# A change to a kernel

A Trainium2 kernel in raw Bass. Each change is traced through the code before it is run; then its result is given, and at the end why.

## The inputs

From the reference program:

~~~python
kernel_name = 'mk_conv_attn_hybrid_d2_conv_nhwc384_r4_0fae6f'
~~~

The reference program's inputs, by name, type and shape:

~~~text
x: float32 [8, 32, 32, 96]
L0_conv_qkv_w: float32 [96, 288]
L0_conv_qkv_b: float32 [288]
L0_conv_proj_w: float32 [96, 96]
L0_conv_proj_b: float32 [96]
L0_conv_rel_pos_h: float32 [63, 16]
L0_conv_rel_pos_w: float32 [63, 16]
L1_attn_w_attn: float32 [96, 288]
L1_attn_w_proj: float32 [96, 96]
L1_ffn_gate_w: float32 [96, 4]
L1_ffn_gate_b: float32 [4]
L1_ffn_w1: float32 [4, 96, 384]
L1_ffn_b1: float32 [4, 384]
L1_ffn_w2: float32 [4, 384, 96]
L1_ffn_b2: float32 [4, 96]
~~~

## The kernel

This version passes the check below. Parts that the changes do not touch are left out, as marked.

~~~python
from contextlib import ExitStack
import concourse.bass as bass
from concourse import mybir
F32 = mybir.dt.float32
F32R = mybir.dt.float32r
BF16 = mybir.dt.bfloat16
ALU = mybir.AluOpType
ACT = mybir.ActivationFunctionType
AX = mybir.AxisListType.X
B, HS, WS, C = 8, 32, 32, 96
T = HS * WS
NH, HD = 6, 16
P = 128
NT = T // P
HALF = 512
NC = T // HALF
PAIRS = NH // 2
NE, HID = 4, 384
HJ = HID // P
# ... lines 20 to 22 left out
WIN = 2 * HS - 1
GN_EPS, LN_EPS, GATE_EPS = 1e-5, 1e-5, 1e-9
REL_STEP = 4
REL_FILLS = HS // (2 * REL_STEP)
ATT_FILLS = NH * NT
# ... lines 28 to 30 left out
STAGES = ("p_gn", "p_qkv0", "gn", "attn1", "p_rel", "lead", "turn", "last_turn", "attn0", "qkv0", "attn0b", "norm", "mix")
LEAD = 6
QKV_AT = 2 * NT + 2
def max_cols(layer, t, kc):
    return max(0, min(HALF, (t + 1) * P - kc * HALF)) if layer else HALF
def max_steps(layer, heads):
    return [(h, t, kc) for h in heads for t in range(NT) for kc in range(NC) if max_cols(layer, t, kc)]
MAX_STEPS = {"attn0": max_steps(0, range(2, NH)), "attn1": max_steps(1, range(2, NH)), "lead": max_steps(0, range(2))}
PER_PAIR = [len(MAX_STEPS[s]) // (PAIRS - 1) for s in ("attn0", "attn1")]
# ... lines 40 to 50 stand in the diff
    if stage == "last_turn":
        return kind == "last"
    if stage in ("gn", "qkv0", "rel"):
        return kind in ("first", "second", "body")
    if stage in ("attn1", "turn", "norm", "a"):
        return kind != "first"
    return kind != "last"
# ... lines 58 to 64 stand in the diff
    return [x for x in steps(stage, kind) if x[0] in ("up", "max", "tmax", "res", "tr", "qk", "val", "val0")]
def by_act(what):
    return what[0] in ("up", "tr", "tmax", "val", "val0")
_ATT = {"attn0": 1, "attn1": 1}
_PROJ = {"norm": 1, "next_mix": 1}
_DEN = {"turn": 1, "next_mix": 1}
_GN = {"p_gn": 1, "gn": 1}
_QKV0 = {"p_qkv0": 1, "qkv0": 1}
_LEVELS = {"p_qkv0": 2, "qkv0": 2, "next_mix": 2}
_NORMS = {**_GN, **_PROJ}
INCS = {
    "xt_in": {"gn": 16}, "x0_in": {"attn0": 16}, "out_done": {"a": 16},
    "gstat": _GN, "xnt_gn": _GN,
    "var_ready": _NORMS, "ln_var": _NORMS, "rs0": _NORMS,
    "t_full": {"p_qkv0": 4, "attn1": ATT_FILLS, "attn0": QKV_AT, "qkv0": 2,
               "attn0b": ATT_FILLS - QKV_AT, "rel": 2, "a": NE * HJ, "next_mix": 7 + 2 * NT},
    "s_full": {**{s: len(m) for s, m in MAX_STEPS.items()}, "norm": 4, "a": 2 * NE},
    "m_full": {"attn1": PAIRS - 1, "lead": 1, "attn0": PAIRS - 1, "a": 1},
    "gsum_full": _GN, "gsum_free": _GN,
    "y_full": {"a": NE},
    "o_free": {s: PAIRS for s in _ATT},
# ... lines 86 to 92 stand in the diff
    "rel_lead": {"p_rel": 4 * REL_FILLS, "rel": 4 * REL_FILLS},
    "rowmax": {"attn1": PAIRS - 1, "lead": 1, "attn0": PAIRS - 1},
    "negmax_in": {"attn1": 16 * (PAIRS - 1), "lead": 16, "attn0": 16 * (PAIRS - 1), "next_mix": 16},
    "p_used": {s: ATT_FILLS for s in _ATT},
# ... lines 97 to 101 left out
    "dve_chain": {"p_gn": 8, "gn": 8, "last_turn": 2, "norm": 8, "a": 12, "next_mix": 10},
# ... lines 103 to 105 left out
INCS["ta_free"] = {"p_qkv0": 2, "rel": 2, "a": NE * HJ, "next_mix": 4}
INCS["r_free"] = {"qkv0": 2}
INCS["t_free"] |= {"p_qkv0": 2, "qkv0": 0, "rel": 0, "a": 0, "next_mix": 3 + 2 * NT}
START = 2
def kind_of(it):
# ... lines 111 to 116 stand in the diff
        return sum(table.get(p, 0) for p in parts(kind))
    return table.get(stage, 0) if there(stage, kind) else 0
def before(sem, stage, kind):
    return sum(incs(sem, s, kind) for s in STAGES[:STAGES.index(stage)])
def total(sem, kind):
    return before(sem, "mix", kind) + incs(sem, "mix", kind)
PER = {s: total(s, "body") for s in INCS}
def upto(sem, it, stage, n):
    kind = kind_of(it)
    here = START + before(sem, stage, kind) + n
    if it is None:
        return here
    here += total(sem, "first")
    if kind == "second":
        return here
    if kind == "last":
        return here + total(sem, "second") + (B - 3) * PER[sem] + total(sem, "pre")
    return it * PER[sem] + (total(sem, "second") - PER[sem] + here)
def att_t(layer, n):
    return ("attn0b", n - QKV_AT) if layer == 0 and n >= QKV_AT else (f"attn{layer}", n)
def att_m(layer, p):
    return ("attn1", p - 1) if layer else ("attn0", p - 1) if p else ("lead", 0)
def next_layer0(it):
    return kind_of(it) in ("first", "second", "body")
def next_lead(it):
    return kind_of(it) != "last"
# ... lines 143 to 148 left out
def build(nc, x_tok, x_t, consts, hots, masks, w_qkv0, b_qkv0, w_p0, b_p0, rel_h, rel_w, w_qkv1, w_p1, gate_w, gate_b,
          w1, b1, w2, b2, out):
    with ExitStack() as ctx:
        def sb(name, shape, dt=F32):
            return ctx.enter_context(nc.sbuf_tensor(name, shape, dt))
        def ps(name, shape):
            return ctx.enter_context(nc.psum_tensor(name, shape, F32))
        sems = {n: ctx.enter_context(nc.semaphore(n)) for n in INCS}
# ... lines 157 to 177 left out
        qr_in = sems["qr_in"]
        ab_in = sems["ab_in"]
        l1_in = sems["l1_in"]
# ... lines 181 to 186 left out
        ta_free = sems["ta_free"]
# ... lines 188 to 196 left out
        t_free, r_free = sems["t_free"], sems["r_free"]
        s_free = sems["s_free"]
        m_free = sems["m_free"]
        y_free = sems["y_free"]
# ... lines 201 to 206 stand in the diff
        ident = cst[:, C_ID:C_ID + P]
        group = cst[0:C, C_GRP:C_GRP + C]
        ident_b = sb("ident_b", [P, P], BF16)
        mask_q = sb("mask_q", [P, P], BF16)
# ... lines 211 to 215 left out
        w2s = sb("w2s", [P, NE * HJ, C])
# ... lines 217 to 225 left out
        xnt = sb("xnt", [C + 1, T])
        xg = sb("xg", [C + 1, T])
        xf = sb("xf", [C + 1, T])
        split = sb("split", [C, 2, 3, T], BF16)
        resid = sb("resid", [C, T])
        qr = sb("qr", [C + 1, NH, T], BF16)
        kr = sb("kr", [C + 1, NH, T], BF16)
        qa = sb("qa", [P, NH, T], BF16)
        ka = sb("ka", [P, NH, T], BF16)
        qb = sb("qb", [C + 1, NH, T], F32R)
        kb = sb("kb", [C + 1, NH, T], F32R)
# ... lines 237 to 245 left out
        au = sb("au", [C, T])
        lb = sb("lb", [C, T])
        il = sb("il", [C, T])
        att = sb("att", [C + 1, T])
        hbuf = probs
        yts = (xg[0:C, :], att[0:C, :])
# ... lines 252 to 261 left out
        psT = ps("psT", [P, 2, T])
# ... lines 263 to 271 left out
        loads = [
            (au[0:2 * HS, :], hots), (probs[:, 0, 0:2 * P], masks), (wqkv[1][:, :], w_qkv1),
            (wp[0][0:C, :], w_p0), (wp[0][C:C + 1, :], b_p0), (wp[1][:, :], w_p1), (gw[0:C, :], gate_w),
            (gw[C:C + 1, :], gate_b),
            (w1s[0:C, :].rearrange("c (e h) -> c e h", e=NE), w1.rearrange("e c h -> c e h")),
            (w1s[C:C + 1, :], b1), (w2s[:, :, :], w2.rearrange("e (j p) c -> p (e j) c", p=P)), (b2s[:, :], b2),
# ... lines 278 to 284 stand in the diff
            for sem in sems.values():
                sp.sem_inc(sem, START)
            sp.dma_start(xg[0:C, :], x_t[0]).then_inc(first_x, 16)
            for dst, src in first_loads:
                sp.dma_start(dst, src).then_inc(first_in, 16)
            for dst, src in loads:
                sp.dma_start(dst, src).then_inc(const_in, 16)
            def fill_slots(dst, src_d, s, slots, heads, done):
                for n, l in enumerate(slots):
                    sp.dma_start(dst[n * HD:(n + 1) * HD, heads, :], src_d[:, s, l, heads]).then_inc(done, 16)
            def gather(it, layer, p):
                sp.wait_ge(o_free, upto("o_free", it, f"attn{layer}", p + 1))
                for hh in range(2):
                    for c in range(NC):
                        h, j = 2 * p + hh, 32 * (2 * hh + c)
                        rows, cols = slice(h * HD, (h + 1) * HD), slice(c * HALF, (c + 1) * HALF)
                        sp.dma_start(au[rows, cols], ot[j:j + HD, p, :]).then_inc(au_in, 16)
                        sp.dma_start(lb[rows, cols], ot[j + HD:j + 2 * HD, p, :]).then_inc(au_in, 16)
            def spill_levels(it, st):
# ... lines 304 to 308 left out
                fill_slots(qr, scr_d, 0, Q_SLOTS, slice(0, NH), qr_in)
            def spill_wide(it, st):
                sp.wait_ge(wide3, upto("wide3", it, st, 1))
                sp.dma_start(scr32[:, 0:2], qb_raw[0:C, 0:2, :]).then_inc(spill_q, 16)
                sp.wait_ge(wide3, upto("wide3", it, st, 2))
# ... lines 314 to 320 stand in the diff
                    rows = slice(64 + n * HD, 64 + (n + 1) * HD)
                    sp.dma_start(qb_raw[rows, heads, :], scr32_d[:, n, heads]).then_inc(ab_in, 16)
                    sp.dma_start(kb_raw[rows, heads, :], scr32_d[:, 3 - n, heads]).then_inc(ab_in, 16)
            def slots1(it):
# ... lines 325 to 329 left out
                sp.wait_ge(rel_full, upto("rel_full", it, "mix", incs("rel_full", "mix", kind_of(it))))
                fill_slots(qr, scr1_d, 0, Q_SLOTS, slice(0, 2), l1_first)
                sp.wait_ge(spill_k, upto("spill_k", it, "mix", 16))
                fill_slots(kr, scr1_d, 1, K_SLOTS, slice(0, 2), l1_first)
                fill_slots(qr, scr1_d, 0, Q_SLOTS, slice(2, NH), l1_in)
                fill_slots(kr, scr1_d, 1, K_SLOTS, slice(2, NH), l1_in)
            def load_x(row):
                sp.dma_start(xg[0:C, :], x_t[row]).then_inc(xt_in, 16)
# ... lines 338 to 342 left out
            def attention0(it, row):
                sp.wait_ge(t_free, upto("t_free", it, "attn0", 0))
                sp.dma_start(x0[:, :, :], x_tok[row]).then_inc(x0_in, 16)
                gather(it, 0, 0)
                if next_layer0(it):
                    spill_levels(it, "qkv0")
# ... lines 349 to 358 stand in the diff
                sp.dma_start(out[row], x2[:, :, :]).then_inc(out_done, 16)
            sp.wait_ge(ta_free, upto("ta_free", None, "p_qkv0", 2))
# ... lines 361 to 368 stand in the diff
            store(0, 0)
            for it in range(1, B - 2):
                attention1(it)
                attention0(it, it + 1)
# ... lines 373 to 381 left out
        def _(pe):
            mm = nc.tensor.matmul
            def take_t(it, stage, n):
                pe.wait_ge(t_free, upto("t_free", it, stage, n - 1))
                return psT[:, t_slot(stage, n), :]
            def take_mixed(it, stage, what):
                all_fills = fills(stage, kind_of(it))
                n = all_fills.index(what)
                until = all_fills[:n - 1] if n >= 2 else []
                act = len([x for x in until if by_act(x)])
                if until and by_act(until[-1]):
                    pe.wait_ge(ta_free, upto("ta_free", it, stage, act))
                else:
                    pe.wait_ge(t_free, upto("t_free", it, stage, len(until) - act))
                return psT[:, t_slot(stage, n), :]
            def qk(layer, o, s):
# ... lines 398 to 402 left out
            def val(layer, o, half):
# ... lines 404 to 432 left out
            def max_scores(it, st, fill):
                h, t, kc = MAX_STEPS[st][fill]
                layer = 1 if st == "attn1" else 0
                n = max_cols(layer, t, kc)
                pe.wait_ge(s_free, upto("s_free", it, st, fill - 1))
                bank = psS[:, s_bank(st, fill), :]
                q, k, rows = ((qa, ka, P), (qr, kr, C))[layer]
                diagonal = layer == 1 and (t + 1) * P <= (kc + 1) * HALF
                last = mm(bank[:, 0:n], q[0:rows, h, t * P:(t + 1) * P], k[0:rows, h, kc * HALF:kc * HALF + n],
                          start=True, stop=not diagonal)
                if diagonal:
                    last = mm(bank[:, n - P:n], ident_b[:, :], mask_q[:, :], start=False, stop=True)
                last.then_inc(s_full, 1)
# ... lines 446 to 451 left out
            def attention(it, layer):
                st, v = f"attn{layer}", vs[layer]
                def scores(p, kt, hh, between):
                    h, q0, ks = 2 * p + hh, q_from(layer, kt), slice(kt * P, (kt + 1) * P)
                    ts, n = att_t(layer, (p * NT + kt) * 2 + hh)
                    if ts == "attn0b" and n < 2 and next_layer0(it):
                        pe.wait_ge(r_free, upto("r_free", it, "qkv0", n + 1))
# ... lines 459 to 461 left out
                    for c in range(NC):
                        a, b = max(q0, c * HALF), (c + 1) * HALF
                        if a < b:
                            if layer == 0:
                                mm(o[:, a:b], ka[:, h, ks], qa[:, h, a:b], start=True, stop=False)
                                last = mm(o[:, a:b], kb[:, h, ks], qb[:, h, a:b], start=False, stop=True)
                            else:
                                last = mm(o[:, a:b], kr[:, h, ks], qr[:, h, a:b], start=True, stop=a != q0)
                                if a == q0:
                                    last = mm(o[:, a:a + P], ident_b[:, :], mask_k[:, :], start=False, stop=True)
                        if c == NC - 1:
                            last.then_inc(t_full, 1)
                        between()
                def values(p, kt):
                    q0 = q_from(layer, kt)
# ... lines 477 to 480 left out
                    for hh in range(2):
                        ts, n = att_t(layer, (p * NT + kt) * 2 + hh)
                        pe.wait_ge(t_free, upto("t_free", it, ts, n + 1))
                        for c in range(NC):
                            a, j = max(q0, c * HALF), 32 * (2 * hh + c)
                            if a >= (c + 1) * HALF:
                                continue
                            end = NT if layer == 0 else (c + 1) * HALF // P
                            last = mm(psO[j:j + 2 * HD, a - c * HALF:HALF], v[:, kt, 2 * p + hh, :],
                                      probs[:, (2 * kt + hh) % 4, a:(c + 1) * HALF], start=kt == 0, stop=kt == end - 1)
# ... lines 491 to 500 stand in the diff
                    ahead = [(st, f) for f in range(p * n + skip, (p + 1) * n)] if p + 1 < PAIRS else []
                    if lead and p:
                        early = range(LEAD_EARLY) if p == 1 else range(LEAD_EARLY, len(MAX_STEPS["lead"]))
                        ahead += [("lead", f) for f in early]
                    points, sent = [0], [0]
                    def between():
                        points[0] += 1
                        until = min(len(ahead), len(ahead) * points[0] // (5 * (NT - 2)))
                        for stage, fill in ahead[sent[0]:until]:
                            if stage == "lead" and fill == 0:
                                pe.wait_ge(ab_in, upto("ab_in", it, "lead", 0))
                            max_scores(it, stage, fill)
# ... lines 513 to 517 left out
                    for kt in range(NT):
# ... lines 519 to 523 left out
                        if kt == 0 and next_q:
                            next_qkv(it, "qkv0")
# ... lines 526 to 537 left out
            def res_norm(it):
                pe.wait_ge(att_ready, upto("att_ready", it, "turn", 1))
                for b in range(NC):
                    pe.wait_ge(s_free, upto("s_free", it, "norm", b - 1))
# ... lines 542 to 546 left out
            def tr_norm(it):
                pe.wait_ge(xn_tok_ready, upto("xn_tok_ready", it, "norm", 1))
                for b in range(NC):
                    pe.wait_ge(s_free, upto("s_free", it, "norm", b + 1))
# ... lines 551 to 554 left out
            def res(it, stage, layer):
                k = C + 1 - layer
                pe.wait_ge(att_ready, upto("att_ready", it, stage, 1))
                o = take_mixed(it, stage, ("res", layer))
                for t in range(NT):
                    a = (t // 4) * HALF + (t % 4) * C
                    last = mm(o[:, a:a + C], att[0:k, t * P:(t + 1) * P], wp[layer][0:k, :], start=True, stop=True)
                last.then_inc(t_full, 1)
            def tr(it, stage, layer):
                pe.wait_ge(xn_tok_ready, upto("xn_tok_ready", it, stage, 1))
                o = take_mixed(it, stage, ("tr", layer))
                for t in range(NT):
                    last = mm(o[0:C, t * P:(t + 1) * P], xn_tok[:, t, :], ident, is_transpose=True, start=True,
                              stop=True)
                last.then_inc(t_full, 1)
            def gate_scores(it):
                pe.wait_ge(s_free, upto("s_free", it, "mix", 0))
                pe.wait_ge(m_free, upto("m_free", it, "mix", 0))
                for t in range(NT):
                    last = mm(psM[:, t * NE:(t + 1) * NE], xf[:, t * P:(t + 1) * P], gw[:, :], start=True, stop=True)
                last.then_inc(m_full, 1)
            def up(it, stage, n):
                if n == 0:
                    pe.wait_ge(s_free, upto("s_free", it, stage, 0))
                o, (x, j) = take_mixed(it, stage, ("up", n)), divmod(n, HJ)
                a = x * HID + j * P
                for c in range(NC):
# ... lines 582 to 595 stand in the diff
                        last.then_inc(s_full, 1)
                    elif c == NC - 1:
                        last.then_inc(h_used, 1)
            def back(it, stage, x):
                i = x
                pe.wait_ge(s_free, upto("s_free", it, stage, 2 * i + 2))
                pe.wait_ge(y_free, upto("y_free", it, stage, i))
                if i == 0:
                    pe.wait_ge(m_free, upto("m_free", it, stage, 1))
                    pe.wait_ge(o_free, upto("o_free", it, stage, 0))
                    pe.wait_ge(rel_free, upto("rel_free", it, stage, incs("rel_free", stage, kind_of(it))))
                for t in range(NT):
                    last = mm(psOM[:, t // 4, (t % 4) * C:(t % 4 + 1) * C], yts[x % 2][:, t * P:(t + 1) * P],
                              ident[0:C, 0:C], is_transpose=True, start=True, stop=True)
                last.then_inc(y_full, 1)
            def first_maxima(it, stage, i):
                o, (h, t) = take_mixed(it, stage, ("max", i)), divmod(i, NT)
                q, k, rows, layer = qr, kr, C, 1
                for c in range(NC):
# ... lines 615 to 618 left out
                    last = mm(o[:, c * HALF:c * HALF + n], q[0:rows, h, t * P:(t + 1) * P],
                              k[0:rows, h, c * HALF:c * HALF + n], start=True, stop=not diagonal)
                    if diagonal:
                        last = mm(o[:, c * HALF + n - P:c * HALF + n], ident_b[:, :], mask_q[:, :], start=False,
                                  stop=True)
                last.then_inc(t_full, 1)
            def mix(it):
                for what, n in steps("mix", kind_of(it)):
                    if what == "gate":
                        gate_scores(it)
                    elif what == "val0":
                        val(0, take_mixed(it, "mix", (what, n)), n)
                    elif what == "rel":
                        if n == 0:
                            pe.wait_ge(qr_in, upto("qr_in", it, "mix", 0))
                            pe.wait_ge(o_free, upto("o_free", it, "mix", 0))
                            pe.wait_ge(gate_max_ready, upto("gate_max_ready", it, "mix", incs("gate_max_ready", "mix", kind_of(it))))
# ... lines 636 to 643 stand in the diff
                        res(it, "mix", n)
                    elif what == "tr":
                        tr(it, "mix", n)
                    elif what == "qk":
                        if n == 0:
                            fs = fills("mix", kind_of(it))
                            written = len([f for f in fs[:fs.index(("tr", 0)) + 1] if by_act(f)])
                            pe.wait_ge(ta_free, upto("ta_free", it, "mix", written))
                        qk(1, take_mixed(it, "mix", ("qk", n)), n)
                    elif what == "val":
                        val(1, take_mixed(it, "mix", ("val", n)), n)
                    elif what == "max":
# ... lines 656 to 658 left out
                    elif what == "tmax":
                        first_rows(it, "mix")
            def first_rows(it, st):
                fs = fills(st, kind_of(it))
                reduced = len([f for f in fs[:fs.index(("max", 2 * NT - 1)) + 1] if not by_act(f)])
# ... lines 664 to 669 stand in the diff
            def next_qkv(it, st):
                pe.wait_ge(xnt_gn, upto("xnt_gn", it, "gn" if st == "qkv0" else "p_gn", 1))
                for s in range(2):
                    qk(0, take_t(it, st, s), s)
                if st == "p_qkv0":
                    for b in range(2):
                        val(0, take_t(it, st, 2 + b), b)
                    pe.wait_ge(ta_free, upto("ta_free", it, st, 2))
            def prologue():
                pe.wait_ge(first_in, 16 * len(first_loads))
                group_means(None, "p_gn")
                pe.wait_ge(ones_set, 1)
                next_qkv(None, "p_qkv0")
                group_means(None, "gn")
                pe.wait_ge(gsum_free, upto("gsum_free", None, "gn", 1))
                pe.wait_ge(const_in, 16 * len(loads))
                pe.wait_ge(setup, n_setup)
                pe.wait_ge(ones_set, n_ones)
# ... lines 688 to 698 stand in the diff
            attention(0, 1)
            attention(0, 0)
            mix(0)
            for it in range(1, B - 2):
                attention(it, 1)
                attention(it, 0)
                mix(it)
            attention(B - 2, 1)
# ... lines 707 to 714 stand in the diff
            o = psOM[j:j + 2 * HS, :, :].rearrange("p b (i r) -> p (b i) r", r=256)[:, :, 0:NH * HS]
            r = slice(REL_STEP * (2 * g + u), REL_STEP * (2 * g + u + 1))
            return ((dst[base:base + HS].rearrange("p h (a b) -> p a h b", b=WS)[:, r],
                     o[0:HS].rearrange("p i (h b) -> p i h b", h=NH)),
                    (dst[base + HS:base + 2 * HS].rearrange("p h (a b) -> p h a b", b=WS)[:, :, :, r],
                     o[HS:2 * HS].rearrange("p i (h a) -> p h a i", h=NH)))
        @block.scalar
        def _(act):
            A = nc.scalar.activation
            def rstd_guess(it, stage, v, lnv, y):
                act.wait_ge(var_ready, upto("var_ready", it, stage, 1))
                A(lnv, v, ACT.Ln).then_inc(ln_var, 1)
                act.wait_ge(ln_var, upto("ln_var", it, stage, 1))
                A(y, lnv, ACT.Exp, scale=-0.5).then_inc(rs0, 1)
            def exp_table():
                nc.scalar.preload_act_table_set("natural_log_exp_and_others")
            def levels_a(it, stage, layer, s):
                n = s if layer == 0 else fills(stage, kind_of(it)).index(("qk", s))
                if s == 0:
                    act.wait_ge(spill_q, upto("spill_q", it, stage, 0))
                    act.wait_ge(spill_k, upto("spill_k", it, stage, 0))
                act.wait_ge(t_full, upto("t_full", it, stage, n + 1))
                A(split[:, s, 0, :], psT[0:C, t_slot(stage, n), :], ACT.Copy, scale=(1.0, SCALE)[s]).then_inc(lvl1, 1)
            def keep_values(it, stage, layer, b):
                n = 2 + b if stage == "p_qkv0" else fills(stage, kind_of(it)).index(("val" if layer else "val0", b))
                act.wait_ge(t_full, upto("t_full", it, stage, n + 1))
                A(vs[layer][:, 4 * b:4 * b + 4, :, 0:HD],
                  psT[:, t_slot(stage, n), 0:4 * C].rearrange("p (t h d) -> p t h d", t=4, h=NH),
                  ACT.Copy).then_inc(ta_free, 1)
            def levels_b(it, stage, layer, s):
                if stage == "qkv0":
                    act.wait_ge(r_free, upto("r_free", it, stage, s + 1))
                else:
                    freed = s + 1
                    if layer == 1:
                        fs = fills(stage, kind_of(it))
                        freed = len([f for f in fs[:fs.index(("qk", s)) + 1] if not by_act(f)])
                    act.wait_ge(t_free, upto("t_free", it, stage, freed))
                A(split[:, s, 1, :], res_of[s][0:C, :], ACT.Copy).then_inc(lvl2, 1)
            def levels_c(it, stage, s):
# ... lines 755 to 757 left out
                A(wide[:, 2 * s + 1, :], split[:, s, 2, :], ACT.Copy).then_inc(wide3, 1)
            def neg_max(it, layer, p):
# ... lines 760 to 762 left out
                A(negm[layer][:, p % 2, :], psM[0:2 * NT, 0:P], ACT.Copy, scale=-1.0).then_inc(m_free, 1)
# ... lines 764 to 767 left out
            def first_negated(it, st):
                fs = fills(st, kind_of(it))
                fill = fs.index(("tmax", 0))
                act.wait_ge(t_full, upto("t_full", it, st, fill + 1))
                act.wait_ge(negmax_in, upto("negmax_in", it, st, 0))
                A(negm[1][:, 0, :], psT[0:2 * NT, t_slot(st, fill), 0:P], ACT.Copy, scale=-1.0).then_inc(ta_free, 1)
                act.wait_ge(ta_free, upto("ta_free", it, st, len([f for f in fs[:fill + 1] if by_act(f)])))
                act.dma_start(qr[C:C + 1, 0:2, :].rearrange("o h (t q) -> o (h t) q", q=P),
                              negm[1][:, 0, :]).then_inc(negmax_in, 16)
            def attention(it, layer):
                st = f"attn{layer}"
                def evacuate(p):
                    if layer == 0 and p == 0 and it is not None:
                        act.wait_ge(att_ready, upto("att_ready", it, "attn0", 0))
                    act.wait_ge(p_used, upto("p_used", it, st, 2 * NT * (p + 1)))
                    act.wait_ge(au_in, upto("au_in", it, st, 0))
                    A(ot[:, p, :], psO, ACT.Copy).then_inc(o_free, 1)
                if layer == 1:
                    exp_table()
                for p in range(PAIRS):
                    next_q = layer == 0 and next_layer0(it)
                    for kt in range(NT):
                        for hh in range(2):
# ... lines 791 to 794 left out
                            q0 = q_from(layer, kt)
                            A(probs[:, n % 4, q0:T], psT[:, t_slot(ts, m), q0:T], ACT.Exp).then_inc(t_free, 1)
# ... lines 797 to 818 left out
            def den(it, stage):
                act.wait_ge(au_in, upto("au_in", it, stage, 0))
                act.wait_ge(lvl3, upto("lvl3", it, stage, 0))
                A(il[:, :], lb[:, :], ACT.Ln).then_inc(lnl, 1)
                act.wait_ge(lnl, upto("lnl", it, stage, 1))
                A(il[:, :], il[:, :], ACT.Exp, scale=-1.0).then_inc(il0, 1)
            def rel_high(it, stage, k):
# ... lines 826 to 831 left out
                A(rows[0], rows[1], ACT.Copy).then_inc(rel_lead, 1)
                A(cols[0], cols[1], ACT.Copy).then_inc(rel_lead, 1)
            def tr(it, stage, layer):
                n = fills(stage, kind_of(it)).index(("tr", layer))
                act.wait_ge(t_full, upto("t_full", it, stage, n + 1))
                A(xnt[0:C, :], psT[0:C, t_slot(stage, n), :], ACT.Copy).then_inc(ta_free, 1)
            def gelu(it, stage, n):
                fill = fills(stage, kind_of(it)).index(("up", n))
# ... lines 840 to 845 left out
                act.wait_ge(t_full, upto("t_full", it, stage, fill + 1))
                A(hbuf[:, n % 4, :], psT[:, t_slot(stage, fill), :], ACT.Gelu).then_inc(ta_free, 1)
            def expert_out(it, stage, x):
                i = x
                act.wait_ge(y_full, upto("y_full", it, stage, max(i - 1, 0)))
                for c in range(NC):
                    act.wait_ge(s_full, upto("s_full", it, stage, 2 * i + c + 1))
                    A(yts[x % 2][:, c * HALF:(c + 1) * HALF], psS[0:C, c, :], ACT.Identity,
                      bias=b2s[:, x:x + 1]).then_inc(s_free, 1)
            def mix(it):
                for what, n in steps("mix", kind_of(it)):
                    if what == "gate":
                        act.wait_ge(gate_max_ready, upto("gate_max_ready", it, "mix", 1))
                        A(g4[:, 1], g4[:, 0], ACT.Exp).then_inc(gate_exp_ready, 1)
                    elif what == "val0":
                        keep_values(it, "mix", 0, n)
                    elif what == "rhi":
                        rel_high(it, "mix", n)
                    elif what == "tmax":
                        first_negated(it, "mix")
                    elif what == "up":
                        gelu(it, "mix", n)
                    elif what == "down" and n % HJ == HJ - 1:
                        expert_out(it, "mix", n // HJ)
                    elif what == "ln":
                        exp_table()
                        den(it, "mix")
                    elif what == "nrm":
                        exp_table()
                        rstd_guess(it, "mix", sm[:, 5, :], sm[:, 6, :], sm[:, 7, :])
                    elif what == "tr":
                        tr(it, "mix", n)
                    elif what == "qk":
                        levels_a(it, "mix", 1, n)
                    elif what == "val":
                        keep_values(it, "mix", 1, n)
                    elif what == "lev":
                        for s in range(2):
# ... lines 884 to 899 stand in the diff
                rel_high(None, "p_rel", k)
            neg_max(None, 0, 0)
            attention(None, 0)
            mix(None)
# ... lines 904 to 914 left out
            den(B - 1, "turn")
# ... lines 916 to 918 left out
        def _(pool):
# ... lines 920 to 924 left out
            def den(it):
# ... lines 926 to 928 left out
                pool.wait_ge(pool_chain, upto("pool_chain", it, "turn", 1))
                g.tensor_tensor(lb[:, :], lb[:, :], il[:, :], ALU.mult).then_inc(pool_chain, 1)
                g.tensor_tensor(att[0:C, :], il[:, :], il[:, :], ALU.add).then_inc(pool_chain, 1)
                pool.wait_ge(pool_chain, upto("pool_chain", it, "turn", 3))
# ... lines 933 to 942 stand in the diff
            level3(0, "qkv0")
            level3(0, "mix")
            for it in range(1, B - 2):
                den(it)
                level3(it, "qkv0")
                level3(it, "mix")
            den(B - 2)
            level3(B - 2, "mix")
        @block.vector
        def _(dve):
            V = nc.vector
            done = [0]
            def ready(ins):
                done[0] += 1
                ins.then_inc(setup, 1)
                dve.wait_ge(setup, done[0])
            def constants():
                dve.wait_ge(const_in, 16 * len(loads))
                dve.wait_ge(first_in, 16 * len(first_loads))
                hot = au[0:2 * HS, :]
                ready(V.tensor_copy(rell[:, :, :], relf[:, :, :]))
                ready(V.scalar_tensor_tensor(out=relr[:, :, :], in0=rell[:, :, :], scalar=cst[0:C, C_S1:C_S1 + 1],
                                             in1=relf[:, :, :], op0=ALU.mult, op1=ALU.add))
                ready(V.tensor_copy(rell[:, :, :], relr[:, :, :]))
                ready(V.scalar_tensor_tensor(out=relt[:, :, :], in0=rell[:, :, :], scalar=cst[0:C, C_S2:C_S2 + 1],
# ... lines 968 to 974 stand in the diff
                for ones in (vs[0][:, :, :, HD:2 * HD], vs[1][:, :, :, HD:2 * HD]):
                    ready(V.memset(ones, 1.0))
                ready(V.memset(mx[0][:, :, :, :], -BIG))
                ready(V.memset(mx[1][:, :, :, :], -BIG))
                while done[0] < n_setup:
                    ready(V.memset(gden[:, 3, :], 1.0))
                assert done[0] == n_setup, done[0]
            count = {}
            def link(it, stage, ins):
                key = (it, stage)
                count[key] = count.get(key, 0) + 1
# ... lines 986 to 993 left out
            def group_stats(it, st):
# ... lines 995 to 998 left out
                for c in range(NC):
                    ins = V.bn_stats(gs6[:, c, :], xg[0:C, c * HALF:(c + 1) * HALF])
# ... lines 1001 to 1020 left out
            def residual(it, stage, layer, s):
# ... lines 1022 to 1025 left out
                V.scalar_tensor_tensor(out=res_of[s][0:C, :], in0=psT[0:C, t_slot(stage, n), :],
                                       scalar=(1.0, SCALE)[s], in1=split[:, s, 0, :], op0=ALU.mult,
                                       op1=ALU.subtract).then_inc(r_free if stage == "qkv0" else t_free, 1)
            def maxima(it, st, fills):
                layer = 1 if st == "attn1" else 0
                for fill in fills:
                    h, t, kc = MAX_STEPS[st][fill]
                    dve.wait_ge(s_full, upto("s_full", it, st, fill + 1))
                    p = h // 2
                    V.reduce_max(mx[layer][:, p % 2, (h % 2) * NT + t, kc:kc + 1],
                                 psS[:, s_bank(st, fill), 0:max_cols(layer, t, kc)], AX).then_inc(s_free, 1)
                    if (fill + 1) % PER_PAIR[layer] == 0:
                        dve.wait_ge(s_free, upto("s_free", it, st, fill + 1))
                        dve.wait_ge(m_full, upto("m_full", it, st, max(p - 1 - layer, 0)))
                        V.tensor_tensor(mrow[:, p % 2, :], mx[layer][:, p % 2, :, 0], mx[layer][:, p % 2, :, 1],
                                        ALU.max).then_inc(rowmax, 1)
            def den(it, st):
# ... lines 1043 to 1048 left out
            def res(it, st, layer):
                old, new = ((x0, x1), (x1, x2))[layer]
                new_b, old_b = (x[:, :, :].rearrange("p (b t) c -> p b (t c)", b=NC) for x in (new, old))
                if layer == 0:
# ... lines 1053 to 1056 left out
                    V.tensor_tensor(new_b, o, old_b, ALU.add).then_inc(t_free, 1)
                    freed = len([f for f in fills(st, kind_of(it))[:n + 1] if not by_act(f)])
                    dve.wait_ge(t_free, upto("t_free", it, st, freed))
                else:
                    dve.wait_ge(out_done, upto("out_done", it, st, 0))
                    for b in range(NC):
                        dve.wait_ge(s_full, upto("s_full", it, st, b + 1))
                        V.tensor_tensor(new_b[:, b], psS[:, b, 0:4 * C], old_b[:, b], ALU.add).then_inc(s_free, 1)
                    dve.wait_ge(s_free, upto("s_free", it, st, 2))
# ... lines 1066 to 1078 left out
            def nrm(it, st, layer):
# ... lines 1080 to 1093 left out
            def gates(it):
# ... lines 1095 to 1116 left out
            def first_maxima(it, st, n):
                fill = fills(st, kind_of(it)).index(("max", n))
# ... lines 1119 to 1121 left out
                dve.wait_ge(t_full, upto("t_full", it, st, fill + 1))
                V.reduce_max(mrow[:, 0, n:n + 1], psT[:, t_slot(st, fill), 0:cols], AX).then_inc(t_free, 1)
            def expert_add(it, stage, x):
# ... lines 1125 to 1127 left out
                for t in range(NT):
                    y = psOM[:, t // 4, (t % 4) * C:(t % 4 + 1) * C]
                    ins = V.scalar_tensor_tensor(out=x2[:, t, :], in0=y, scalar=g4[:, 0, t, x:x + 1],
                                                 in1=x2[:, t, :], op0=ALU.mult, op1=ALU.add)
                ins.then_inc(y_free, 1)
            def norm(it):
                res(it, "norm", 1)
                nrm(it, "norm", 1)
                for b in range(NC):
                    dve.wait_ge(s_full, upto("s_full", it, "norm", 2 + b + 1))
                    V.tensor_copy(xf[0:C, b * HALF:(b + 1) * HALF], psS[0:C, b, :]).then_inc(s_free, 1)
            def rel_low(it, stage, k):
                g, u = divmod(k, 2)
                views = zip(rel_views(qa, 64, g, u), rel_views(qb, 0, g, u))
                for i, (lead, rest) in enumerate(views):
                    dve.wait_ge(rel_lead, upto("rel_lead", it, stage, 2 * k + i + 1))
                    ins = V.tensor_tensor(rest[0], rest[1], lead[0], ALU.subtract)
                ins.then_inc(rel_free, 1)
            def mix(it):
                st = "mix"
                for what, n in steps(st, kind_of(it)):
                    if what == "gate":
                        gate_max(it)
                    elif what == "gates":
                        gates(it)
                        dve.wait_ge(m_free, upto("m_free", it, st, 1))
                    elif what == "rlo":
                        rel_low(it, st, n)
                    elif what == "back":
                        expert_add(it, st, n)
                    elif what == "den":
                        den(it, st)
                    elif what == "res":
                        res(it, st, n)
                    elif what == "nrm":
                        nrm(it, st, n)
                    elif what == "qk":
                        residual(it, st, 1, n)
                    elif what == "lev":
                        dve.wait_ge(lvl2, upto("lvl2", it, st, 2))
                        V.tensor_tensor(split[:, 1, 2, :], res_of[1][0:C, :], split[:, 1, 1, :],
# ... lines 1169 to 1177 stand in the diff
                    group_var(it, "gn")
                    maxima(it, "attn1", range(per + 6, per + 22))
                    group_norm(it, "gn")
                    maxima(it, "attn1", range(per + 22, 2 * per))
                else:
                    maxima(it, "attn1", range(per, 2 * per))
                if next_lead(it):
                    maxima(it, "lead", range(len(MAX_STEPS["lead"])))
            def attention0(it):
                per = PER_PAIR[0]
                if next_layer0(it):
                    ahead = per + per * 5 // (5 * (NT - 2))
                    maxima(it, "attn0", range(ahead))
                    for s in range(2):
                        residual(it, "qkv0", 0, s)
                    maxima(it, "attn0", range(ahead, 2 * per))
                else:
                    maxima(it, "attn0", range(2 * per))
# ... lines 1196 to 1198 left out
            for s in range(2):
                residual(None, "p_qkv0", 0, s)
# ... lines 1201 to 1276 left out
~~~

## The check

Each version is built for the chip and then run in the instruction-level simulator with its race detector on. The run must end, and the outputs must be finite and agree with the reference within bounds. A version can fail by a data race, a semaphore race, a deadlock, NaN or inf, wrong values, a read of memory that it has not written, or a refusal by the build. The simulator fills memory that was never written with NaN and refuses most reads of bytes that still belong to an earlier tile. The race detector takes semaphore waits and drains, with what follows from them, as order. Queue order serves between TensorE's matmuls and transposes, except in the row-tile case below; on another engine it does not order a compute instruction's write after an earlier compute instruction's read, whatever the distance. It also counts as data races, when nothing orders them, two engines on one PSUM bank and 32-partition quadrant, reads included; two matmuls from different row tiles of one tiling mode into one bank and quadrant; and two Pool instructions in which different Q7 cores both read or both write the same 16 partitions, the cores being counted from each operand's start partition. A wait on an engine's compute instruction covers its earlier compute instructions. Most reads of SBUF or PSUM bytes last written under another tensor's name are refused, padding included.

## Change 1, to the kernel above

~~~diff
--- before.py
+++ after.py
@@ -40,11 +40,11 @@
 LEAD_EARLY = 8
 MAXES = [("max", i) for i in range(2 * NT)]
 def seq(text):
-    names = {"u": "up", "d": "down", "b": "back", "m": "max", "R": "rel", "H": "rhi", "L": "rlo", "v": "val0", "V": "val", "q": "qk"}
-    return [(names.get(w.rstrip("0123456789"), w.rstrip("0123456789")), int(w.lstrip("abcdefghijklmnopqrstuvwxyzRHLV") or 0))
+    names = {"u": "up", "D": "downa", "d": "down", "b": "back", "m": "max", "R": "rel", "H": "rhi", "L": "rlo", "v": "val0", "V": "val", "q": "qk"}
+    return [(names.get(w.rstrip("0123456789"), w.rstrip("0123456789")), int(w.lstrip("abcdefghijklmnopqrstuvwxyzDRHLV") or 0))
             for w in text.split()]
-MIX = seq("gate gates u0 u1 R0 d0 H0 L0 H1 L1 v0 u2 d1 v1 ln den R1 u3 d2 u4 H2 L2 u5 res H3 d3 nrm L3 u6 d4 d5 tr R2 H4 L4 q0 q1 lev V0 "
-          "d6 V1 H5 L5 u7 u8 R3 d7 H6 L6 H7 L7 u9 b0 d8 b1 u10 m0 m1 m2 m3 d9 m4 m5 m6 u11 m7 m8 m9 d10 m10 m11 b2 d11 m12 m13 m14 m15 b3 tmax")
+MIX = seq("gate gates u0 u1 R0 d0 H0 L0 H1 L1 v0 u2 d1 v1 ln den R1 u3 d2 u4 H2 L2 u5 res H3 d3 nrm L3 u6 d4 d5 tr R2 H4 L4 q0 q1 lev V0 d6 V1 "
+          "H5 L5 u7 u8 R3 d7 H6 L6 H7 L7 u9 b0 d8 b1 u10 m0 m1 m2 m3 D9 m4 d9 m5 u11 m6 D10 m7 d10 m8 m9 m10 b2 m11 m12 m13 m14 m15 D11 tmax d11 lead1 b3")
 def there(stage, kind):
     if stage in ("p_gn", "p_qkv0", "p_rel"):
         return kind == "first"
@@ -58,7 +58,7 @@
 def parts(kind):
     return [p for p in ("rel", "a", "next_mix") if there(p, kind)]
 def part_of(what):
-    return "a" if what[0] in ("up", "down", "back", "gate", "gates") else "rel" if what[0] in ("rel", "rhi", "rlo", "val0") else "next_mix"
+    return "a" if what[0] in ("up", "down", "downa", "back", "gate", "gates") else "rel" if what[0] in ("rel", "rhi", "rlo", "val0") else "next_mix"
 def steps(stage, kind):
     return [x for x in MIX if part_of(x) in parts(kind)]
 def fills(stage, kind):
@@ -86,7 +86,7 @@
     "lvl1": _LEVELS, "lvl2": _LEVELS, "lvl3": {"p_qkv0": 2, "qkv0": 2, "next_mix": 1},
     "lvl3_k1": {"next_mix": 1}, "wide3": {"p_qkv0": 2, "qkv0": 2},
     "spill_q": {"p_qkv0": 32, "qkv0": 32, "next_mix": 16}, "spill_k": {"p_qkv0": 32, "qkv0": 32, "next_mix": 16},
-    "qr_in": {"p_qkv0": 96, "qkv0": 96}, "ab_in": {"p_qkv0": 384, "qkv0": 384},
+    "qr_in": {"p_qkv0": 96, "qkv0": 96}, "ab_in": {"p_qkv0": 192, "qkv0": 384},
     "l1_in": {"next_mix": 192}, "l1_first": {"next_mix": 192},
     "rel_full": {"p_rel": 2 * REL_FILLS, "rel": 2 * REL_FILLS},
     "rel_free": {"p_rel": 2 * REL_FILLS, "rel": 2 * REL_FILLS},
@@ -111,6 +111,8 @@
     if it is None:
         return "first"
     return "body" if not isinstance(it, int) else {0: "second", B - 2: "pre", B - 1: "last"}.get(it, "body")
+def after(it):
+    return 0 if it is None else it + 1
 def incs(sem, stage, kind):
     table = INCS[sem]
     if stage == "mix":
@@ -201,6 +203,8 @@
         const_in = ctx.enter_context(nc.semaphore("const_in"))
         setup = ctx.enter_context(nc.semaphore("setup"))
         first_in = ctx.enter_context(nc.semaphore("first_in"))
+        hot_set = ctx.enter_context(nc.semaphore("hot_set"))
+        first_heads = ctx.enter_context(nc.semaphore("first_heads"))
         ones_set = ctx.enter_context(nc.semaphore("ones_set"))
         first_x = ctx.enter_context(nc.semaphore("first_x"))
         cst = sb("cst", [P, C_END])
@@ -278,7 +282,7 @@
             (relf[:, 0, :], rel_h), (relf[:, 1, :], rel_w),
         ]
         first_loads = [(cst[:, :], consts), (wqkv[0][0:C, :], w_qkv0), (wqkv[0][C:C + 1, :], b_qkv0)]
-        n_setup, n_ones = 25, 6
+        n_setup, n_ones = 17, 6
         block = ctx.enter_context(nc.Block())
         @block.sync
         def _(sp):
@@ -314,7 +318,7 @@
                 sp.dma_start(scr32[:, 2:4], qb_raw[0:C, 2:4, :]).then_inc(spill_k, 16)
                 sp.wait_ge(spill_q, upto("spill_q", it, st, 32))
                 sp.wait_ge(spill_k, upto("spill_k", it, st, 32))
-            def operands0(heads):
+            def operands0(heads, ab_in):
                 fill_slots(qa, scr_d, 0, Q_SLOTS[:4], heads, ab_in)
                 fill_slots(ka, scr_d, 1, K_SLOTS[:4], heads, ab_in)
                 for n in range(2):
@@ -349,10 +353,10 @@
                 gather(it, 0, 1)
                 if next_layer0(it):
                     spill_wide(it, "qkv0")
-                    operands0(slice(0, 4))
+                    operands0(slice(0, 4), ab_in)
                 gather(it, 0, 2)
                 if next_layer0(it):
-                    operands0(slice(4, NH))
+                    operands0(slice(4, NH), ab_in)
                 slots1(it)
             def store(it, row):
                 sp.wait_ge(y_free, upto("y_free", it, "mix", NE))
@@ -361,8 +365,8 @@
             load_x(1)
             spill_levels(None, "p_qkv0")
             spill_wide(None, "p_qkv0")
-            operands0(slice(0, 4))
-            operands0(slice(4, NH))
+            operands0(slice(0, 2), first_heads)
+            operands0(slice(2, NH), ab_in)
             attention0(None, 0)
             attention1(0)
             attention0(0, 1)
@@ -491,10 +495,6 @@
                         last.then_inc(p_used, 1)
                 n = PER_PAIR[layer]
                 lead = layer == 1 and next_lead(it)
-                if layer == 1:
-                    pe.wait_ge(l1_in, upto("l1_in", it, "attn1", 0))
-                    for fill in range(LEAD):
-                        max_scores(it, st, fill)
                 for p in range(PAIRS):
                     next_q = layer == 0 and p == 1 and next_layer0(it)
                     skip = LEAD if layer == 1 and p == 0 else 0
@@ -582,14 +582,15 @@
                     last = mm(o[:, c * HALF:(c + 1) * HALF], w1s[:, a:a + P], xf[:, c * HALF:(c + 1) * HALF],
                               start=True, stop=True)
                 last.then_inc(t_full, 1)
-            def down(it, stage, n):
+            def down(it, stage, n, halves):
                 x, j = divmod(n, HJ)
-                if j == 0:
-                    pe.wait_ge(s_free, upto("s_free", it, stage, 2 * x))
-                fs = fills(stage, kind_of(it))
-                written = len([f for f in fs[:fs.index(("up", n)) + 1] if by_act(f)])
-                pe.wait_ge(ta_free, upto("ta_free", it, stage, written))
-                for c in range(NC):
+                if halves[0] == 0:
+                    if j == 0:
+                        pe.wait_ge(s_free, upto("s_free", it, stage, 2 * x))
+                    fs = fills(stage, kind_of(it))
+                    written = len([f for f in fs[:fs.index(("up", n)) + 1] if by_act(f)])
+                    pe.wait_ge(ta_free, upto("ta_free", it, stage, written))
+                for c in halves:
                     last = mm(psS[0:C, c, :], w2s[:, n, :], hbuf[:, n % 4, c * HALF:(c + 1) * HALF], start=j == 0,
                               stop=j == HJ - 1)
                     if j == HJ - 1:
@@ -636,8 +637,15 @@
                         bias(it, "mix", n)
                     elif what == "up":
                         up(it, "mix", n)
+                    elif what == "downa":
+                        down(it, "mix", n, (0,))
                     elif what == "down":
-                        down(it, "mix", n)
+                        down(it, "mix", n, (1,) if ("downa", n) in MIX else (0, 1))
+                    elif what == "lead":
+                        nxt = after(it)
+                        pe.wait_ge(l1_in, upto("l1_in", nxt, "attn1", 0))
+                        for fill in range(LEAD):
+                            max_scores(nxt, "attn1", fill)
                     elif what == "back":
                         back(it, "mix", n)
                     elif what == "res":
@@ -664,6 +672,9 @@
                 pe.wait_ge(t_free, upto("t_free", it, st, reduced))
                 o = take_mixed(it, st, ("tmax", 0))
                 mm(o[0:2 * NT, 0:P], mrow[:, 0, :], ident, is_transpose=True, start=True, stop=True).then_inc(t_full, 1)
+            def keep_warm(n):
+                for _ in range(n):
+                    mm(psT[:, 1, 0:4 * C], ident, w2s[:, 0:4, :], start=True, stop=True)
             def group_means(it, st):
                 pe.wait_ge(gstat, upto("gstat", it, st, 1))
                 mm(psM[0:C, 256:258], group, gst[:, :], start=True, stop=True).then_inc(gsum_full, 1)
@@ -688,11 +699,13 @@
                 pe.wait_ge(qr_in, upto("qr_in", None, "p_rel", 0))
                 for g in range(REL_FILLS):
                     bias(None, "p_rel", g)
-                pe.wait_ge(ab_in, upto("ab_in", None, "lead", 0))
+                pe.wait_ge(first_heads, 192)
+                pe.wait_ge(hot_set, NH)
                 pe.wait_ge(rel_free, upto("rel_free", None, "lead", 0))
                 for fill in range(len(MAX_STEPS["lead"])):
                     max_scores(None, "lead", fill)
                 transpose_max(None, 0, 0)
+                pe.wait_ge(ab_in, upto("ab_in", None, "lead", 0))
             prologue()
             attention(None, 0)
             mix(None)
@@ -707,8 +720,12 @@
             attention(B - 2, 0)
             mix(B - 2)
             attention(B - 1, 1)
+            pe.wait_ge(t_free, upto("t_free", B - 1, "attn0", 0))
+            keep_warm(14)
             res_norm(B - 1)
+            keep_warm(9)
             tr_norm(B - 1)
+            keep_warm(2)
             mix(B - 1)
         def rel_views(dst, base, g, u):
             j = 2 * HS * u
@@ -884,16 +901,18 @@
                             levels_b(it, "mix", 1, s)
             exp_table()
             rstd_guess(None, "p_gn", gm[:, 3:4], gm[:, 4:5], gm[:, 5:6])
-            for s in range(2):
-                levels_a(None, "p_qkv0", 0, s)
-            for b in range(2):
-                keep_values(None, "p_qkv0", 0, b)
-            for s in range(2):
-                levels_b(None, "p_qkv0", 0, s)
+            levels_a(None, "p_qkv0", 0, 0)
+            levels_b(None, "p_qkv0", 0, 0)
+            levels_a(None, "p_qkv0", 0, 1)
+            keep_values(None, "p_qkv0", 0, 0)
+            levels_b(None, "p_qkv0", 0, 1)
+            keep_values(None, "p_qkv0", 0, 1)
             for s in range(2):
                 levels_c(None, "p_qkv0", s)
+            act.wait_ge(const_in, 16 * len(loads))
+            for h in range(NH):
+                A(kb[0:64, h, :], au[0:2 * HS, :], ACT.Copy).then_inc(hot_set, 1)
             rstd_guess(None, "gn", gm[:, 3:4], gm[:, 4:5], gm[:, 5:6])
-            act.wait_ge(const_in, 16 * len(loads))
             act.wait_ge(setup, n_setup)
             act.wait_ge(ones_set, n_ones)
             for k in range(2 * REL_FILLS):
@@ -933,10 +952,11 @@
                 g.tensor_tensor(il[:, :], att[0:C, :], lb[:, :], ALU.subtract).then_inc(pool_chain, 1)
                 pool.wait_ge(pool_chain, upto("pool_chain", it, "turn", 4))
                 g.tensor_tensor(att[0:C, :], il[:, :], au[:, :], ALU.mult).then_inc(att_ready, 1)
-            for ones in (xg[C:C + 1, :], xnt[C:C + 1, :], xf[C:C + 1, :], att[C:C + 1, :], kr[C:C + 1, :, :],
-                         kb[C:C + 1, :, :].bitcast(F32)):
+            for ones in (xg[C:C + 1, :], xnt[C:C + 1, :], xf[C:C + 1, :], att[C:C + 1, :]):
                 nc.gpsimd.memset(ones, 1.0).then_inc(ones_set, 1)
             level3(None, "p_qkv0")
+            for ones in (kr[C:C + 1, :, :], kb[C:C + 1, :, :].bitcast(F32)):
+                nc.gpsimd.memset(ones, 1.0).then_inc(ones_set, 1)
             level3(None, "qkv0")
             level3(None, "mix")
             den(0)
@@ -968,7 +988,6 @@
                                              in1=relr[:, :, :], op0=ALU.mult, op1=ALU.add))
                 for h in range(NH):
                     ready(V.tensor_copy(ka[64:128, h, :], hot))
-                    ready(V.tensor_copy(kb[0:64, h, :], hot))
                 ready(V.tensor_copy(ident_b[:, :], ident))
                 ready(V.tensor_copy(mask_q[:, :], probs[:, 0, 0:P]))
                 ready(V.tensor_copy(mask_k[:, :], probs[:, 0, P:2 * P]))
@@ -1169,9 +1188,11 @@
                                         ALU.subtract).then_inc(lvl3_k1, 1)
                     elif what == "max":
                         first_maxima(it, st, n)
+                    elif what == "lead":
+                        maxima(after(it), "attn1", range(LEAD))
             def attention1(it):
                 per = PER_PAIR[1]
-                maxima(it, "attn1", range(per))
+                maxima(it, "attn1", range(LEAD, per))
                 if next_layer0(it):
                     group_stats(it, "gn")
                     maxima(it, "attn1", range(per, per + 6))
~~~

### Trace

1. Hunks in order.
 - `seq`/`MIX`: new names `D`→`downa` and `lead`. D9, D10 and D11 precede d9, d10 and d11. u11 moves after m5, b2 after m10, and tmax before d11. `lead1` sits before `b3`.
 - `part_of`: `downa` joins part "a".
 - `ab_in` for p_qkv0: 384→192.
 - `after(it)` added.
 - Semaphores `hot_set` and `first_heads` added; `n_setup` 25→17.
 - `operands0` takes the semaphore. The prologue splits heads 0:2 / 2:6.
 - The `LEAD` fills of psS leave `attention` and move to `mix`.
 - `down(…, halves)` writes psS banks c=0 and c=1 separately.
 - `keep_warm` writes psT[:, 1, 0:384].
 - The prologue waits on `first_heads`, `hot_set`, then later `ab_in`.
 - ACT reorders the p_qkv0 levels and writes kb[0:64] from au.
 - Pool moves the kr and kb ones memsets after `level3`.
 - DVE drops the kb copy, takes `maxima` for the lead in `mix`, and starts attention1 at LEAD.

2. Parsing. "lead1" gives ("lead", 1) and "D9" gives ("downa", 9). `fills` filters by name, so neither new step becomes a psT fill. "lead" falls in "next_mix", absent only for kind "last". mix(None) leads for 0, mix(0) for 1, and mix(B-2) for B-1, so every attention 1 has exactly one lead on PE and one on DVE. Fills 0 to 5 are taken in the lead and 6 onward later, on both sides. This closes.

3. Order of the fills. `take_mixed` computes `until = all_fills[:n - 1]` from the new list, and splits its count between `ta_free` and `t_free`. Moving u11 and m6 keeps this consistent on PE, ACT and DVE. b2 follows m10 on both PE and DVE. This closes.

4. Half downs. For n=9, D9 waits `s_free` at 2*3=6 and the gelu count, then writes c=0; d9 writes c=1 and increments `h_used`. n=10 is the same in shape. For n=11, j=2: D11 increments `s_full` to 7 and d11 to 8. The totals are still 8 `s_full` and one `h_used` per j<2. The two banks hold separate accumulation groups, and the matmuls between them go to psT. ACT reaches expert_out(3) after tmax and needs both increments, and PE issues both without needing it. No cycle.

5. `setup` count. There are 4 rel operations, 6 ka copies, 3 casts and masks, 2 ones and 2 mx, which is 17. The former count was 23 plus two filler memsets of gden[:, 3, :], now gone. The lines that use gden are left out; the printed loop is only padding to a count, so nothing is held against it.

6. Prologue operands. `operands0` issues 4+4+2*2=12 DMAs, 192 increments. `first_heads` starts at 0 and is waited at 192. `ab_in` gets 192 on top of START, matching the table. The lead maxima use qa and ka heads 0 and 1 only, which are covered. ka[64:128] is under `setup` and qa[64:] under `rel_free`. The wait on `ab_in` comes before attention(None, 0), where heads 2 and up are read. This closes.

7. kb rows. ACT writes rows 0:64 after `const_in`, SP rows 64:96, Pool row 96: disjoint. PE waits `hot_set` at 6 and `ones_set` at 6. au is overwritten by `gather` only after `o_free`, a later ACT increment, so the reads of au are covered. ACT reading SBUF and writing SBUF with Copy is legal.

8. ACT order a0 b0 a1 k0 b1 k1. b0 needs residual 0, which needs lvl1=1, given by a0. a1 needs fill 1, which waits nothing new. k0 needs fill 2, which waits for residual 0. b1 needs residual 1, which needs a1. k1 needs fill 3, which waits for residual 1. No cycle in the printed waits; `residual`'s own waits are left out. Pool's moved memsets sit behind level3 of p_qkv0, which none of the `ones_set` waits at 6 precedes. This closes.

9. `keep_warm`. PE first waits `t_free` for all exps of attention 1 in B-1. The output is 384 fp32 in one bank of slot 1, with K=128. The following users of that slot are PE writes in queue order, and all use full row tiles (97 or 128 rows). Nobody reads the dummy values. w2s came under `const_in`. This closes.

10. The lead in psS. The code is `pe.wait_ge(l1_in, …)`, then max_scores(nxt, "attn1", fill), which waits `s_free` at upto(nxt, "attn1", fill - 1). Let S be the `s_free` value at the start of mix(0). The mix emits 8 `s_full` and expert_out increments `s_free` 8 times, so upto(nxt, "attn1", 0) = S+8. The INCS line for `s_free` is left out, but `back` waits 2*3+2=8 in the same stage, and the eight printed increments agree.
 - Fill 0 waits S+7, fill 1 S+8, fill 2 S+9.
 - ACT in expert_out(3): c=0 waits `s_full` 7 and brings S+7; c=1 waits `s_full` 8, reads psS[0:C, 1, :], and brings S+8.

11. Question: can anything but ACT's c=1 supply S+8? At S+7 PE issues fill 0 (heads from 2, t=0, kc=0, 128 columns) and increments `s_full` to its ninth. DVE is at "lead", and `maxima(after(it), "attn1", range(LEAD))` waits only for that ninth `s_full`, then does `reduce_max(...).then_inc(s_free, 1)`. Nothing in this chain waits for ACT's c=1. DVE's increment and ACT's are unordered, and either can be the eighth.

12. Did the earlier order close it? Before, b3 preceded the fills. `back(3)` waits `s_free` at S+8 before PE emits any attn1 fill, so all ACT increments were in before a DVE one could exist. Now `lead1` stands in front of b3 and that wait comes too late. `l1_in` is raised by SP's DMAs and says nothing of expert_out(3). `tmax` lies before expert_out(3) on ACT and orders nothing after it.

13. Consequence. Fill 1's wait at S+8 can be met by DVE's increment while ACT still reads bank 1; the fill may then write a bank in use (`s_bank` is left out). The same holds for back(3)'s wait at S+8, though it comes after fill 1's. mix(None) has no part "a", so it is clean; mix(0) is the first with the fault, and all up to mix(B-2) repeat it. The separate `ta_free` and `t_free` counts show the same hazard being kept apart for psT.

14. Weighing. Deadlock, space and legality close. The unordered ACT and DVE increments on `s_free` exist on every schedule, by dependence and not by timing. They show as a wait that different increments can meet; a bank race on psS is the second form of the same fault. The forecast is a semaphore race in mix(0).

Verdict before the run: it fails with a semaphore race (chance of passing: 10 in 100).

### Result

The version failed with a semaphore race.

~~~text
SemaphoreRace: PE (I-3407) waits for semaphore $143 s_free >= 254, which can be met by Activation (I-12891) (incremented it to 254) and also by DVE (I-17077) (incremented it to 255): on hardware the wait may pass after either.
~~~

## Trying a fix

Steps 10 to 13 found it: 254 is their S+8 after mix(0), Activation's increment is `expert_out(3)`, c=1, and DVE's, 255 in the run, is fill 0's maximum. PE must wait for 254 before fill 0; this keeps `lead1` ahead of `b3`.

~~~diff
--- before.py
+++ after.py
@@ -645,4 +645,5 @@
                         nxt = after(it)
                         pe.wait_ge(l1_in, upto("l1_in", nxt, "attn1", 0))
+                        pe.wait_ge(s_free, upto("s_free", nxt, "attn1", 0))
                         for fill in range(LEAD):
                             max_scores(nxt, "attn1", fill)
~~~

Every DVE maximum of the lead now follows a PE wait that only Activation's eighth increment completes, so fill 1's wait and that of `back(3)` see DVE increments ordered after the counted ones. Activation needs only D11, d11, tmax and an earlier back, all issued before `lead1`, so no cycle appears. In mix(None) the count is that of attention 0. The remaining risk is a second fault in left-out lines or the reordered prologue, which seems smaller. Chance of passing: 84 in 100.

The patched version passed the check.

The pass confirms that the added wait cures the fault; the patched version was not run on a chip. Fill 0 now also waits for Activation's read of bank 1, which the earlier count did not ask of it. Moving `lead1` behind `b3` would also serve. "Every DVE maximum of the lead" is too wide: in `mix(None)` part "a" is absent, and DVE's own increments meet the wait. "Activation needs only" omits `first_negated`'s `negmax_in` wait, which the lead does not feed.

## Why change 1 failed

The rule is the race detector's: an increment that a wait did not count is safe when ordered after the wait, or after the increments that the wait counted; here it was neither. Before the change, `back(3)` stood ahead of the attn1 fills and gave that order.

A chip is exposed too: `back(3)` could transpose `yts[1]` before Activation writes its second half. If `s_bank` gives bank 1, a fill could collide with Activation's read; the Trainium skill's PSUM page calls that an error.

The trace in hindsight. The forecast was right. Step 11 decided it, with the values of step 10: S is 246, and the printed increments sum to the reported count. That sum also confirms `mix(0)` as the first place, as step 13 said. Step 12 correctly names `back(3)` as the lost protection. Steps 10 to 12 hold.

Step 10 inferred the hidden `s_free` table from printed increments, and the message bears it out. Step 13's bank race rests on the left-out `s_bank`; the result does not show it, and the patched version's added wait orders all lead fills after Activation's reads. Step 13 stopped short of the stale `yts[1]` read behind `back(3)`'s wait. Step 8 left `residual`'s waits unseen; the patched version keeps that order and passes.

To carry over. When work that frees a shared semaphore from another engine is moved ahead of the last wait on the old engine's increments, check that each new increment is ordered after that wait, or after the increments that the wait counts. A first fill that waits for the full old count, not one less, is one way to give that order.
